# A change to a kernel

A Trainium2 kernel in Tile for eight cores. Each change is traced through the code before it is run; then its result is given, and at the end why.

## The inputs

From the reference program:

~~~python
kernel_name = 'mk_seq_postln_d1_jaxref_r8_d91f28'
~~~

The reference program's inputs, by name, type and shape, before any split over the cores:

~~~text
L0_attn_x: bfloat16 [8, 512, 256]
L0_attn_w_qkv: bfloat16 [256, 768]
L0_attn_w_out: bfloat16 [256, 256]
L0_ffn_gate_w: bfloat16 [16, 256]
L0_ffn_gate_b: bfloat16 [16]
L0_ffn_w1: bfloat16 [16, 176, 256]
L0_ffn_b1: bfloat16 [16, 176]
L0_ffn_w2: bfloat16 [16, 256, 176]
L0_ffn_b2: bfloat16 [16, 256]
L0_ffn_w3: bfloat16 [16, 176, 256]
L0_ffn_b3: bfloat16 [16, 176]
L0_ffn_ws1: bfloat16 [352, 256]
L0_ffn_bs1: bfloat16 [352]
L0_ffn_ws2: bfloat16 [256, 352]
L0_ffn_bs2: bfloat16 [256]
L0_ffn_ws3: bfloat16 [352, 256]
L0_ffn_bs3: bfloat16 [352]
~~~

## The kernel

This version passes the check below.

~~~python
import concourse.bass as bass
import concourse.tile as tile
from concourse import mybir
BF = mybir.dt.bfloat16
F32 = mybir.dt.float32
FH = mybir.dt.float16
AF = mybir.ActivationFunctionType
ALU = mybir.AluOpType
AX = mybir.AxisListType
NT = 25
def input_shard_spec():
    return {"L0_attn_x": (("core_a", "core_b", "hbm"), None, None)}
def kernel(tc, ins, outs):
    nc = tc.nc
    x2 = ins["L0_attn_x"][:, :, :].rearrange("a s d -> (a s) d")
    out = outs[0]
    PE, DVE, ACT, POOL, SP = nc.tensor, nc.vector, nc.scalar, nc.gpsimd, nc.sync
    with tc.sbuf_pool(name="const", bufs=1) as cp, tc.sbuf_pool(name="work", bufs=2) as wk, \
            tc.tile_pool(name="dr", bufs=1, space=bass.MemoryType.DRAM) as dp, \
            tc.psum_pool(name="ps", bufs=1) as ps:
        xT = cp.tile([128, 2, 512], BF, name="xT")
        wq = cp.tile([128, 2, 768], BF, name="wq")
        SP.dma_start_transpose(out=xT[:], in_=x2)
        wqd = ins["L0_attn_w_qkv"][:, :].rearrange("(k p) c -> p k c", p=128)
        ACT.dma_start(out=wq[:, :, 0:512], in_=wqd[:, :, 0:512])
        ACT.dma_start(out=wq[:, :, 512:768], in_=wqd[:, :, 512:768])
        wo = cp.tile([128, 2, 256], BF, name="wo")
        ACT.dma_start(out=wo[:], in_=ins["L0_attn_w_out"][:, :].rearrange("(k p) c -> p k c", p=128))
        bn = cp.tile([128, 128], BF, name="bn")
        b2a = cp.tile([17, 256], BF, name="b2a")
        gb = cp.tile([128, 16], BF, name="gb")
        gwT = cp.tile([128, 2, 16], BF, name="gwT")
        w1T = cp.tile([128, 2, 3168], BF, name="w1T")
        w3T = cp.tile([128, 2, 3168], BF, name="w3T")
        w2T = cp.tile([128, NT, 2, 128], BF, name="w2T")
        w2n = cp.tile([128, 2, 3200], BF, name="w2n")
        wz = cp.tile([128, 512], BF, name="wz")
        DVE.memset(wz[:], 0.0)
        DVE.memset(bn[:], 0.0)
        DVE.memset(w2n[:, :, 3168:3200], 0.0)
        SP.dma_start_transpose(out=gwT[:], in_=ins["L0_ffn_gate_w"][:, :])
        SP.dma_start_transpose(out=w1T[:, :, 0:2816], in_=ins["L0_ffn_w1"][:, :, :].rearrange("e h d -> (e h) d"))
        SP.dma_start_transpose(out=w3T[:, :, 0:2816], in_=ins["L0_ffn_w3"][:, :, :].rearrange("e h d -> (e h) d"))
        SP.dma_start_transpose(out=w1T[:, :, 2816:3168], in_=ins["L0_ffn_ws1"][:, :])
        SP.dma_start_transpose(out=w3T[:, :, 2816:3168], in_=ins["L0_ffn_ws3"][:, :])
        for dt in range(2):
            SP.dma_start(out=w2n[:, dt, 0:2816].rearrange("p (e h) -> p e h", e=16),
                         in_=ins["L0_ffn_w2"][:, dt * 128:dt * 128 + 128, :].rearrange("e d h -> d e h"))
        SP.dma_start(out=w2n[:, :, 2816:3168], in_=ins["L0_ffn_ws2"][:, :].rearrange("(k p) c -> p k c", p=128))
        for dt in range(2):
            SP.dma_start_transpose(out=w2T[:, :, dt, :], in_=w2n[:, dt, :])
        pm = cp.tile([128, 2], F32, name="pm")
        pz = cp.tile([128, 4], F32, name="pz")
        POOL.memset(pz[:], 1.0)
        POOL.affine_select(pz[:], pz[:], [[-32, 4]], ALU.is_ge, 0.0, base=0, channel_multiplier=1)
        POOL.affine_select(pz[:], pz[:], [[32, 4]], ALU.is_ge, 0.0, base=15, channel_multiplier=-1)
        POOL.tensor_tensor(pz[:, 0:2], pz[:, 0:2], pz[:, 2:4], op=ALU.add)
        POOL.tensor_tensor(pm[:, 0:1], pz[:, 0:1], pz[:, 1:2], op=ALU.add)
        POOL.tensor_scalar(pm[:, 1:2], pm[:, 0:1], -1.0, 1.0, op0=ALU.mult, op1=ALU.add)
        ident = cp.tile([128, 128], BF, name="ident")
        POOL.memset(ident[:], 1.0)
        POOL.affine_select(ident[:], ident[:], [[1, 128]], ALU.is_equal, 0.0, base=0, channel_multiplier=-1)
        eb = cp.tile([128, 16], F32, name="eb")
        POOL.memset(eb[:], 2.718281828459045)
        warm = cp.tile([128, 1], F32, name="warm")
        ACT.activation(warm[:], eb[:, 0:1], AF.Exp)
        mhalf = cp.tile([128, 2], F32, name="mhalf")
        POOL.memset(mhalf[:], -0.5)
        for r0, bm, bs in ((0, "L0_ffn_b1", "L0_ffn_bs1"), (32, "L0_ffn_b3", "L0_ffn_bs3")):
            POOL.dma_start(out=bn[r0:r0 + 22, :], in_=ins[bm][:, :].flatten().rearrange("(t p) -> t p", p=128))
            POOL.dma_start(out=bn[r0 + 22:r0 + 24, :], in_=ins[bs][0:256].rearrange("(t p) -> t p", p=128))
            POOL.dma_start(out=bn[r0 + 24:r0 + 25, 0:96], in_=ins[bs][256:352].rearrange("(t p) -> t p", p=96))
        POOL.dma_start(out=gb[:], in_=ins["L0_ffn_gate_b"][:].partition_broadcast(128))
        POOL.dma_start(out=b2a[0:16, :], in_=ins["L0_ffn_b2"][:, :])
        POOL.dma_start(out=b2a[16:17, :], in_=ins["L0_ffn_bs2"][:].rearrange("(o d) -> o d", o=1))
        idh = cp.tile([128, 128], FH, name="idh")
        idf = cp.tile([128, 128], F32, name="idf")
        id2 = cp.tile([128, 2, 256], BF, name="id2")
        def identities():
            DVE.memset(id2[:], 0.0)
            DVE.tensor_copy(idh[:], ident[:])
            DVE.tensor_copy(idf[:], ident[:])
            for k in range(2):
                DVE.tensor_copy(id2[:, k, k * 128:k * 128 + 128], ident[:])
        qT = [cp.tile([128, 2, 256], FH, name=f"qT{i}") for i in range(2)]
        kT = [[cp.tile([128, 2, 256], FH, name=f"kT{i}{par}") for i in range(2)] for par in range(2)]
        vaug = cp.tile([128, 4, 16, 17], FH, name="vaug")
        DVE.memset(vaug[:, :, :, 16:17], 1.0)
        chunks = [(0, 2), (2, 1), (3, 1)]
        NC = len(chunks)
        x1T = [cp.tile([128, 2, 128 * k], BF, name=f"x1T{c}") for c, (_, k) in enumerate(chunks)]
        cwT = [cp.tile([17, 128 * k], BF, name=f"cwT{c}") for c, (_, k) in enumerate(chunks)]
        cB = [cp.tile([128, 22, 128 * k], BF, name=f"cB{c}") for c, (_, k) in enumerate(chunks)]
        mine = [cp.tile([128, k, 256], BF, name=f"mine{c}") for c, (_, k) in enumerate(chunks)]
        every = [cp.tile([128, 8, 256 * k], BF, name=f"every{c}") for c, (_, k) in enumerate(chunks)]
        bT = cp.tile([128, 64], F32, name="bT")
        bh = cp.tile([128, 32], F32, name="bh")
        def kk(hf):
            cs = slice(hf * 256, hf * 256 + 256)
            p = ps.tile([128, 2, 256], F32, name="pk", tag="m")
            for mt in range(2):
                for k in range(2):
                    PE.matmul(p[:, mt, :], lhsT=wq[:, k, 256 + mt * 128:256 + mt * 128 + 128], rhs=xT[:, k, cs],
                              start=(k == 0), stop=(k == 1))
            for par in range(2):
                DVE.tensor_scalar(kT[par][hf][:], p[:], pm[:, par:par + 1], None, op0=ALU.mult)
        def qq(hf):
            cs = slice(hf * 256, hf * 256 + 256)
            p = ps.tile([128, 2, 256], F32, name="pq", tag="h", bufs=2)
            for mt in range(2):
                for k in range(2):
                    PE.matmul(p[:, mt, :], lhsT=wq[:, k, mt * 128:mt * 128 + 128], rhs=xT[:, k, cs],
                              start=(k == 0), stop=(k == 1))
            if hf == 0:
                ACT.activation(qT[hf][:], p[:], AF.Copy)
            else:
                DVE.tensor_copy(qT[hf][:], p[:])
        def vv(hf):
            p = ps.tile([128, 2, 256], F32, name="qv", tag="h", bufs=2)
            for s in range(2):
                j = hf * 2 + s
                for k in range(2):
                    PE.matmul(p[:, s, :], lhsT=xT[:, k, j * 128:j * 128 + 128], rhs=wq[:, k, 512:768],
                              start=(k == 0), stop=(k == 1))
            DVE.tensor_copy(vaug[:, hf * 2:hf * 2 + 2, :, 0:16], p[:].rearrange("p s (h d) -> p s h d", d=16))
        def biases():
            bps = ps.tile([128, 64], BF, name="bps", tag="m")
            PE.transpose(bps[:], bn[0:64, :], ident[0:64, 0:64])
            DVE.tensor_copy(bT[:], bps[:])
            DVE.tensor_scalar(bh[:], bps[:, 0:32], 0.5, None, op0=ALU.mult)
        units = []
        for j in range(4):
            nh = (4, 2, 1, 1)[j]
            for a in range(4 // nh):
                for rp in (0, 2):
                    hs = [[8 * mt + 2 * r + par for mt in range(2) for par in range(2)][a * nh:a * nh + nh] for r in (rp, rp + 1)]
                    units.append((j, hs))
        def score(unit, sp):
            j, hs = unit
            w, nh = (j + 1) * 128, len(hs[0])
            st = sp.tile([128, 2, 512], F32, name="st", tag="st", bufs=2)
            for gi in range(nh):
                for i in range(j + 1):
                    for s in range(2):
                        h = hs[s][gi]
                        r = (h % 8) // 2
                        c = gi * w + i * 128
                        PE.matmul(st[:, s, c:c + 128], lhsT=kT[h % 2][i // 2][r * 32:r * 32 + 32, h // 8, (i % 2) * 128:(i % 2) * 128 + 128],
                                  rhs=qT[j // 2][r * 32:r * 32 + 32, h // 8, (j % 2) * 128:(j % 2) * 128 + 128], start=True, stop=True,
                                  tile_position=(r * 32, 0))
            pt = wk.tile([128, 2, 512], FH, name="pt", bufs=4)
            ACT.activation(pt[:, :, 0:nh * w], st[:, :, 0:nh * w], AF.Exp, scale=0.25)
            dv = pt[:, :, 0:nh * w].rearrange("p s (g w) -> p s g w", g=nh)[:, :, :, j * 128:j * 128 + 128]
            lsel[0] = POOL.affine_select(dv, dv, [[0, 2], [0, nh], [1, 128]], ALU.is_ge, 0.0, base=0, channel_multiplier=-1)
            return pt
        def values(unit, pt, ob):
            j, hs = unit
            o = ob[:, 0:272].rearrange("p (h d) -> p h d", d=17)
            w = (j + 1) * 128
            for s in range(2):
                for gi, h in enumerate(hs[s]):
                    for i in range(j + 1):
                        c = gi * w + i * 128
                        PE.matmul(o[:, h, :], lhsT=pt[:, s, c:c + 128], rhs=vaug[:, i, h, :], start=(i == 0), stop=(i == j))
        def post(j, ob):
            o = ob[:, 0:272].rearrange("p (h d) -> p h d", d=17)
            rs = wk.tile([128, 16], F32, name="rs")
            DVE.reciprocal(rs[:], o[:, :, 16])
            att = wk.tile([128, 256], FH, name="att")
            DVE.tensor_tensor(att[:].rearrange("p (h d) -> p h d", d=16), o[:, :, 0:16],
                              rs[:].unsqueeze(2).to_broadcast([128, 16, 16]), op=ALU.mult)
            c = max(i for i in range(NC) if chunks[i][0] <= j)
            tt = j - chunks[c][0]
            pt_ = ("m", "h", "m", "m")[j]
            tsl = slice(j * 128, j * 128 + 128)
            csl = slice(tt * 128, tt * 128 + 128)
            ap_ = ps.tile([128, 2, 128], FH, name="ap_", tag=pt_, bufs=1 + (pt_ == "h"))
            for k in range(2):
                PE.transpose(ap_[:, k, :], att[:, k * 128:k * 128 + 128], idh[:])
            attT = wk.tile([128, 2, 128], FH, name="attT")
            DVE.tensor_copy(attT[:], ap_[:])
            r1 = ps.tile([128, 256], F32, name="r1", tag=pt_, bufs=1 + (pt_ == "h"))
            for k in range(2):
                PE.matmul(r1[:], lhsT=xT[:, k, tsl], rhs=id2[:, k, :], start=(k == 0), stop=False)
            for k in range(2):
                PE.matmul(r1[:], lhsT=attT[:, k, :], rhs=wo[:, k, :], start=False, stop=(k == 1))
            st6 = wk.tile([128, 6], F32, name="st6")
            mv = wk.tile([128, 2], F32, name="mv")
            DVE.bn_stats(st6[:], r1[:])
            DVE.bn_aggr(mv[:], st6[:])
            DVE.tensor_scalar(mv[:, 1:2], mv[:, 1:2], 1e-5, None, op0=ALU.add)
            POOL.tensor_tensor(mv[:, 1:2], mv[:, 1:2], mhalf[:, 0:1], op=ALU.pow)
            x1 = wk.tile([128, 256], F32, name="x1")
            DVE.tensor_scalar(x1[:], r1[:], mv[:, 0:1], mv[:, 1:2], op0=ALU.subtract, op1=ALU.mult)
            xp = ps.tile([128, 2, 128], F32, name="xp", tag=pt_, bufs=1 + (pt_ == "h"))
            for k in range(2):
                PE.transpose(xp[:, k, :], x1[:, k * 128:k * 128 + 128], idf[:])
            DVE.tensor_copy(x1T[c][:, :, csl], xp[:])
            xlo = wk.tile([128, 2, 128], BF, name="xlo")
            DVE.tensor_tensor(xlo[:], xp[:], x1T[c][:, :, csl], op=ALU.subtract)
            gs = ps.tile([128, 16], F32, name="gs", tag=pt_, bufs=1 + (pt_ == "h"))
            for k in range(2):
                PE.matmul(gs[:], lhsT=x1T[c][:, k, csl], rhs=gwT[:, k, :], start=(k == 0), stop=False)
            for k in range(2):
                PE.matmul(gs[:], lhsT=xlo[:, k, :], rhs=gwT[:, k, :], start=False, stop=(k == 1))
            gm = wk.tile([128, 1], F32, name="gm")
            DVE.tensor_reduce(gm[:], gs[:], axis=AX.X, op=ALU.max, negate=True)
            pr = wk.tile([128, 16], F32, name="pr")
            sm = wk.tile([128, 1], F32, name="sm")
            if j < 3:
                lexp[0] = ACT.activation(pr[:], gs[:], AF.Exp, bias=gm[:], accum_out=sm[:])
            else:
                DVE.tensor_scalar(pr[:], gs[:], gm[:], None, op0=ALU.add)
                POOL.tensor_tensor(pr[:], eb[:], pr[:], op=ALU.pow)
                DVE.tensor_reduce(sm[:], pr[:], axis=AX.X, op=ALU.add)
            DVE.reciprocal(sm[:], sm[:])
            DVE.tensor_scalar(pr[:], pr[:], sm[:], None, op0=ALU.mult)
            bi = wk.tile([128, 16], F32, name="bi")
            DVE.tensor_tensor(bi[:], pr[:], gb[:], op=ALU.add)
            t8 = wk.tile([128, 8], F32, name="t8")
            DVE.max(out=t8[:], in_=bi[:])
            cw = wk.tile([128, 17], F32, name="cw")
            POOL.memset(cw[:, 16:17], 1.0)
            DVE.scalar_tensor_tensor(cw[:, 0:16], bi[:], t8[:, 5:6], pr[:], op0=ALU.is_ge, op1=ALU.mult)
            cps = ps.tile([17, 128], F32, name="cps", tag=pt_, bufs=1 + (pt_ == "h"))
            PE.transpose(cps[:], cw[:], idf[:])
            DVE.tensor_copy(cwT[c][:, tt * 128:tt * 128 + 128], cps[:])
            if tt == chunks[c][1] - 1:
                spread(c)
        def spread(c):
            W = 128 * chunks[c][1]
            cd = dp.tile([176, W], BF, name=f"cd{c}")
            SP.dma_start(out=cd[:].rearrange("(e m) s -> e m s", m=11),
                         in_=cwT[c][0:16, :].unsqueeze(1).to_broadcast([16, 11, W]))
            for q in range(8):
                SP.dma_start(out=cB[c][q * 16:q * 16 + 16, :, :],
                             in_=cd[:].rearrange("(t q) s -> q t s", q=8)[q].partition_broadcast(16))
        order = [22, 23, 24] + list(range(22))
        ybank = {}
        def up(c, n, h, tanh):
            t = order[n]
            M = 96 if t == 24 else 128
            W = 128 * chunks[c][1]
            for s, wT in ((0, w1T), (1, w3T)):
                for k in range(2):
                    PE.matmul(h[0:M, s, 0:W], lhsT=wT[:, k, t * 128:t * 128 + M], rhs=x1T[c][:, k, :],
                              start=(k == 0), stop=(k == 1))
            g = wk.tile([128, 256], BF, name="g", bufs=14)
            a = wk.tile([128, 256], BF, name="a", bufs=4)
            u = g if t >= 22 else wk.tile([128, 256], BF, name="u", bufs=14)
            if tanh:
                v = wk.tile([128, 256], BF, name="v", bufs=2)
                ACT.activation(a[0:M, 0:W], h[0:M, 0, 0:W], AF.Tanh, bias=bh[0:M, t:t + 1], scale=0.5)
                DVE.tensor_scalar(a[0:M, 0:W], a[0:M, 0:W], 0.5, 0.5, op0=ALU.mult, op1=ALU.add)
                DVE.scalar_tensor_tensor(v[0:M, 0:W], h[0:M, 0, 0:W], bT[0:M, t:t + 1], a[0:M, 0:W], op0=ALU.add, op1=ALU.mult)
                a = v
            else:
                i_act = ACT.activation(a[0:M, 0:W], h[0:M, 0, 0:W], AF.Silu, bias=bT[0:M, t:t + 1])
                if lexp[0] is not None:
                    tc.add_manual_dep(i_act.ins, lexp[0].ins.name, mybir.DependencyInfo(
                        mybir.DependencyClass.NoSync, mybir.DependencyReason.DATA), reason="act table")
                    lexp[0] = None
            DVE.scalar_tensor_tensor(u[0:M, 0:W], h[0:M, 1, 0:W], bT[0:M, 32 + t:33 + t], a[0:M, 0:W], op0=ALU.add, op1=ALU.mult)
            if t < 22:
                (POOL if c > 0 and n % 2 else DVE).tensor_tensor(g[:, 0:W], u[:, 0:W], cB[c][:, t, :], op=ALU.mult)
            return (c, n, t, M, g)
        def down(c, n, t, M, g):
            K = chunks[c][1]
            if n == 0:
                ybank[c] = (ypool[0] if c % 2 == 0 else ps).tile([128, 512], F32, name="y", tag="yo"[c % 2])
            y = ybank[c][:].rearrange("p (t d) -> p t d", t=2)
            if n == 0:
                for tt in range(K):
                    ts = slice(tt * 128, tt * 128 + 128)
                    PE.matmul(y[:, tt, :], lhsT=cwT[c][:, ts], rhs=b2a[:], start=(tt == 0), stop=False, skip_group_check=True)
                    for k in range(2):
                        PE.matmul(y[:, tt, :], lhsT=x1T[c][:, k, ts], rhs=id2[:, k, :], start=False, stop=False,
                                  skip_group_check=True)
            for tt in range(K):
                PE.matmul(y[:, tt, :], lhsT=g[0:M, tt * 128:tt * 128 + 128],
                          rhs=w2T[0:M, t, :, :].rearrange("p a b -> p (a b)"), start=False, stop=(n == NT - 1),
                          skip_group_check=True)
            if n < NT - 1:
                return
            mv = wk.tile([128, 2, 2], F32, name="mvb")
            for tt in range(K):
                st6 = wk.tile([128, 6], F32, name="st6b")
                DVE.bn_stats(st6[:], y[:, tt, :])
                DVE.bn_aggr(mv[:, tt, :], st6[:])
            DVE.tensor_scalar(mv[:, 0:K, 1], mv[:, 0:K, 1], 1e-5, None, op0=ALU.add)
            POOL.tensor_tensor(mv[:, 0:K, 1], mv[:, 0:K, 1], mhalf[:, 0:K], op=ALU.pow)
            for tt in range(K):
                DVE.tensor_scalar(mine[c][:, tt, :], y[:, tt, :], mv[:, tt, 0:1], mv[:, tt, 1:2], op0=ALU.subtract, op1=ALU.mult)
        grp = [list(range(8))]
        def send(c):
            with tc.collective(replica_groups=grp, shared_outs=[every[c][:]], sems=1) as cc:
                (recv,) = cc.sems
                inc = cc.remote_dma_broadcast_einops(every[c][:], mine[c][:].rearrange("p t d -> p (t d)"), remote_sem=recv,
                                                     repeat="R p f -> S p R f")
                cc.wait_inc(recv, inc, acquire=[every[c][:]])
            t0, K = chunks[c]
            for tt in range(K):
                for e, r in ((SP, 0), (ACT if c == NC - 1 else SP, 4)):
                    e.dma_start(out=out[r:r + 4, (t0 + tt) * 128:(t0 + tt) * 128 + 128, :].rearrange("r p d -> p r d"),
                                in_=every[c][:, r:r + 4, tt * 256:tt * 256 + 256])
        lsel, lexp, ypool = [None], [None], [None]
        pend, o, gq = [], None, []
        todo = [(c, n) for c in range(NC) for n in range(NT)]
        UP0, TANH = 14, 8
        def flush():
            nonlocal o
            unit, pt = pend.pop(0)
            if o is None:
                o = ps.tile([128, 512], F32, name="o", tag="o")
            values(unit, pt, o)
            if not pend or pend[0][0][0] != unit[0]:
                post(unit[0], o)
                o = None
        sp_order = tc.manual_schedule(engines={mybir.EngineType.SP})
        sp_order.__enter__()
        with tc.psum_pool(name="sp", bufs=1) as sp:
            with tc.manual_schedule(engines={mybir.EngineType.PE, mybir.EngineType.DVE}):
                wp = ps.tile([128, 512], F32, name="wp", tag="o")
                for _ in range(7):
                    PE.matmul(wp[:], lhsT=wz[:, 0:128], rhs=wz[:], start=True, stop=True)
                kk(0)
                qq(0)
                vv(0)
                for n in range(2):
                    pend.append((units[n], score(units[n], sp)))
                kk(1)
                qq(1)
                pend.append((units[2], score(units[2], sp)))
                flush()
                vv(1)
            identities()
            for n, unit in enumerate(units):
                if n < 3:
                    continue
                pend.append((unit, score(unit, sp)))
                if n == 6:
                    biases()
                if len(pend) > 2:
                    flush()
                if n >= UP0 and n - UP0 < TANH:
                    c, m = todo.pop(0)
                    gq.append(up(c, m, ps.tile([128, 2, 256], F32, name="h", tag="h", bufs=2), True))
        while pend:
            flush()
        tc.hold_ready_signals(grp, lsel[0].ins)
        with tc.psum_pool(name="hp", bufs=1) as hp:
            i = 0
            ypool[0] = hp
            while todo:
                c, m = todo.pop(0)
                if i % 5 < 3:
                    h = hp.tile([128, 2, 256], F32, name="h2", tag="h2", bufs=3)
                else:
                    h = ps.tile([128, 2, 256], F32, name="h", tag="h", bufs=2)
                gq.append(up(c, m, h, c == 0 and m < TANH))
                i += 1
                for _ in range(2):
                    if len(gq) > 3:
                        q = gq.pop(0)
                        down(*q)
                        if q[1] == NT - 1:
                            send(q[0])
            for q in gq:
                down(*q)
            send(NC - 1)
        sp_order.__exit__(None, None, None)
~~~

## The check

Each version is built for the chip and then run in the instruction-level simulator with its race detector on. The run must end, and the outputs must be finite and agree with the reference within bounds. A version can fail by a data race, a semaphore race, a deadlock, NaN or inf, wrong values, a read of memory that it has not written, or a refusal by the build. The simulator fills memory that was never written with NaN and refuses most reads of bytes that still belong to an earlier tile. Tile gives a tile its slot at its first write; tiles of one tag take their slots in the order in which the code first writes them, while other ready work may be reordered; a deadlock over slots is found when the kernel is built.

## Change 1, to the kernel above

~~~diff
--- before.py
+++ after.py
@@ -33,22 +33,26 @@
         w1T = cp.tile([128, 2, 3168], BF, name="w1T")
         w3T = cp.tile([128, 2, 3168], BF, name="w3T")
         w2T = cp.tile([128, NT, 2, 128], BF, name="w2T")
-        w2n = cp.tile([128, 2, 3200], BF, name="w2n")
+        w2n = [cp.tile([128, 3200], BF, name=f"w2n{i}") for i in range(2)]
         wz = cp.tile([128, 512], BF, name="wz")
         DVE.memset(wz[:], 0.0)
+        wh = cp.tile([128, 240], FH, name="wh")
+        DVE.memset(wh[:], 0.0)
         DVE.memset(bn[:], 0.0)
-        DVE.memset(w2n[:, :, 3168:3200], 0.0)
+        for dt in range(2):
+            DVE.memset(w2n[dt][:, 3168:3200], 0.0)
         SP.dma_start_transpose(out=gwT[:], in_=ins["L0_ffn_gate_w"][:, :])
         SP.dma_start_transpose(out=w1T[:, :, 0:2816], in_=ins["L0_ffn_w1"][:, :, :].rearrange("e h d -> (e h) d"))
         SP.dma_start_transpose(out=w3T[:, :, 0:2816], in_=ins["L0_ffn_w3"][:, :, :].rearrange("e h d -> (e h) d"))
         SP.dma_start_transpose(out=w1T[:, :, 2816:3168], in_=ins["L0_ffn_ws1"][:, :])
         SP.dma_start_transpose(out=w3T[:, :, 2816:3168], in_=ins["L0_ffn_ws3"][:, :])
         for dt in range(2):
-            SP.dma_start(out=w2n[:, dt, 0:2816].rearrange("p (e h) -> p e h", e=16),
-                         in_=ins["L0_ffn_w2"][:, dt * 128:dt * 128 + 128, :].rearrange("e d h -> d e h"))
-        SP.dma_start(out=w2n[:, :, 2816:3168], in_=ins["L0_ffn_ws2"][:, :].rearrange("(k p) c -> p k c", p=128))
+            ds = slice(dt * 128, dt * 128 + 128)
+            SP.dma_start(out=w2n[dt][:, 2816:3168], in_=ins["L0_ffn_ws2"][ds, :])
+            SP.dma_start(out=w2n[dt][:, 0:2816].rearrange("p (e h) -> p e h", e=16),
+                         in_=ins["L0_ffn_w2"][:, ds, :].rearrange("e d h -> d e h"))
         for dt in range(2):
-            SP.dma_start_transpose(out=w2T[:, :, dt, :], in_=w2n[:, dt, :])
+            SP.dma_start_transpose(out=w2T[:, :, dt, :], in_=w2n[dt][:])
         pm = cp.tile([128, 2], F32, name="pm")
         pz = cp.tile([128, 4], F32, name="pz")
         POOL.memset(pz[:], 1.0)
@@ -60,10 +64,8 @@
         ident = cp.tile([128, 128], BF, name="ident")
         POOL.memset(ident[:], 1.0)
         POOL.affine_select(ident[:], ident[:], [[1, 128]], ALU.is_equal, 0.0, base=0, channel_multiplier=-1)
-        eb = cp.tile([128, 16], F32, name="eb")
-        POOL.memset(eb[:], 2.718281828459045)
         warm = cp.tile([128, 1], F32, name="warm")
-        ACT.activation(warm[:], eb[:, 0:1], AF.Exp)
+        ACT.activation(warm[:], wz[:, 0:1], AF.Exp)
         mhalf = cp.tile([128, 2], F32, name="mhalf")
         POOL.memset(mhalf[:], -0.5)
         for r0, bm, bs in ((0, "L0_ffn_b1", "L0_ffn_bs1"), (32, "L0_ffn_b3", "L0_ffn_bs3")):
@@ -153,8 +155,10 @@
             dv = pt[:, :, 0:nh * w].rearrange("p s (g w) -> p s g w", g=nh)[:, :, :, j * 128:j * 128 + 128]
             lsel[0] = POOL.affine_select(dv, dv, [[0, 2], [0, nh], [1, 128]], ALU.is_ge, 0.0, base=0, channel_multiplier=-1)
             return pt
-        def values(unit, pt, ob):
+        def values(unit, pt, ob, warm, first):
             j, hs = unit
+            for i in range(warm):
+                PE.matmul(ob[:, 272:512], lhsT=pt[:, 0, 0:128], rhs=wh[:, 0:240], start=(first and i == 0), stop=True, skip_group_check=True)
             o = ob[:, 0:272].rearrange("p (h d) -> p h d", d=17)
             w = (j + 1) * 128
             for s in range(2):
@@ -207,12 +211,9 @@
             DVE.tensor_reduce(gm[:], gs[:], axis=AX.X, op=ALU.max, negate=True)
             pr = wk.tile([128, 16], F32, name="pr")
             sm = wk.tile([128, 1], F32, name="sm")
+            ex = ACT.activation(pr[:], gs[:], AF.Exp, bias=gm[:], accum_out=sm[:])
             if j < 3:
-                lexp[0] = ACT.activation(pr[:], gs[:], AF.Exp, bias=gm[:], accum_out=sm[:])
-            else:
-                DVE.tensor_scalar(pr[:], gs[:], gm[:], None, op0=ALU.add)
-                POOL.tensor_tensor(pr[:], eb[:], pr[:], op=ALU.pow)
-                DVE.tensor_reduce(sm[:], pr[:], axis=AX.X, op=ALU.add)
+                lexp[0] = ex
             DVE.reciprocal(sm[:], sm[:])
             DVE.tensor_scalar(pr[:], pr[:], sm[:], None, op0=ALU.mult)
             bi = wk.tile([128, 16], F32, name="bi")
@@ -306,13 +307,14 @@
         lsel, lexp, ypool = [None], [None], [None]
         pend, o, gq = [], None, []
         todo = [(c, n) for c in range(NC) for n in range(NT)]
-        UP0, TANH = 14, 8
-        def flush():
+        UP0, TANH, WARM = 14, 8, 2
+        def flush(warm=0):
             nonlocal o
             unit, pt = pend.pop(0)
-            if o is None:
+            first = o is None
+            if first:
                 o = ps.tile([128, 512], F32, name="o", tag="o")
-            values(unit, pt, o)
+            values(unit, pt, o, warm, first)
             if not pend or pend[0][0][0] != unit[0]:
                 post(unit[0], o)
                 o = None
@@ -331,7 +333,7 @@
                 kk(1)
                 qq(1)
                 pend.append((units[2], score(units[2], sp)))
-                flush()
+                flush(WARM)
                 vv(1)
             identities()
             for n, unit in enumerate(units):
@@ -341,7 +343,7 @@
                 if n == 6:
                     biases()
                 if len(pend) > 2:
-                    flush()
+                    flush(WARM if n < UP0 else 0)
                 if n >= UP0 and n - UP0 < TANH:
                     c, m = todo.pop(0)
                     gq.append(up(c, m, ps.tile([128, 2, 256], F32, name="h", tag="h", bufs=2), True))
~~~

### Trace

1. The hunks in diff order.
 - `w2n` changes from one `[128, 2, 3200]` tile to two `[128, 3200]` tiles. The memsets, the loads and the two transposes into `w2T` are renamed, and the `ws2` load becomes two loads placed first.
 - `wh`, fp16 `[128, 240]`, is added and memset by DVE.
 - `eb` is removed. The warming Exp reads `wz[:, 0:1]`.
 - `values` gains `warm` and `first`. It issues `warm` matmuls into `ob[:, 272:512]`, tag "o".
 - `post` uses the ACT Exp for every j. `lexp[0]` is set only for j < 3.
 - `flush` gains `warm=0`. One call in the manual block passes `WARM`, and the loop passes `WARM if n < UP0 else 0`.

2. Does every byte of each `w2n[dt]` have a writer before the transpose? Columns 3168:3200 come from the memset and 2816:3168 from `ins["L0_ffn_ws2"][ds, :]`, which is [128, 352]. Columns 0:2816 come from the `w2` load, 16 × 176 = 2816. The sum is 3200, which is 25 × 128, so the out `w2T[:, :, dt, :]` matches. The old view `(k p) c -> p k c` put row k*128+p at [p, k], and `ds` for dt = k selects the same rows. Tile orders each transpose after the three writers of its own tile. The two `ws2` reads are plain reads of an input. For transposes in flight together, the Trainium skill's DMA page puts the danger between different streams. All transposes here are issued from SP, which is one stream. Closed.

3. Does any use of `eb` remain? Its readers were the `warm` activation and the `POOL.tensor_tensor(pr[:], eb[:], pr[:], op=ALU.pow)` line, and both are gone. `wz` is memset to 0.0 before the activation, so Exp(0) = 1 is finite, and `warm` is not read elsewhere. The argument `warm` in `values` and `flush` hides the tile only inside those functions. A bf16 SBUF input with an fp32 output is legal on ACT.

4. The new Exp for j = 3: `ex = ACT.activation(pr[:], gs[:], AF.Exp, bias=gm[:], accum_out=sm[:])`. `gm` is the negated maximum, so this gives exp(gs − max) and its row sum, the same quantity as the removed three lines. `pr` and `sm` are written whole by ACT before `DVE.reciprocal(sm[:], sm[:])`. `gs` sits in the "m" bank. DVE reads it for `gm`, then ACT reads it with `bias=gm[:]`, so the two accesses are ordered by data. `cps` of the same tag takes the slot after `gs` is released, which now includes the ACT read. Tile puts all accessors into the release.

5. Can moving this Exp to ACT deadlock? The Exp waits for `gs`, which needs `xlo`, `x1T` and PE work on the "m" slot. None of these waits for a Silu through `lexp`. `lexp[0]` after `post(3)` still holds the j = 2 Exp, and the first Silu gets its NoSync edge after that one, on the same engine and earlier in the code. Silus may be placed before or after the j = 3 Exp. If a Silu stands between, the table is switched back for Exp; the skill's activation page says a pass places a load before each activation that needs one, so this costs time only. `up` tiles use "h" and "h2", not "m", so no slot cycle arises. Closed.

6. The warm matmuls: `PE.matmul(ob[:, 272:512], lhsT=pt[:, 0, 0:128], rhs=wh[:, 0:240], ...)`. K = 128, M = 128, N = 240, both operands fp16 in SBUF, output fp32. The tile is [128, 512] fp32, exactly one 2 KiB bank, so columns 272 to 511 end at its edge. Who wrote `pt[:, 0, 0:128]`? The Exp wrote 0:nh*w, which is 512 for j = 0 and j = 1, and 384 for j = 2, so 128 columns always exist. For j = 0 the block is also the one that `affine_select` rewrites, and Tile tracks that write before the read. `wh` is memset in full before the manual block. Zero times finite values gives 0.

7. Written bits, the sharp question: can a warm matmul destroy a head's partial sum? Unit counts are 2, 4, 8, 8 for j = 0..3, so units 0–1, 2–5, 6–13, 14–21.
 - Unit 0, in the manual block: `first` is true. Warm 0 has start=True, clears the bank's bits and writes 0 into 272:512. Warm 1 has start=False, finds its bits set and adds 0. Head 0 then starts with i = 0, clearing the bank again; each head's group runs from start to stop before the next head.
 - Unit 1, flushed at n = 3: `first` is false, so both warms have start=False. The bits at 272:512 were cleared by the last head's start, so warm 0 overwrites with 0 and warm 1 adds 0. No bit of 0:272 is cleared, and no data there is touched.
 - Middle, unit 6, flushed at n = 8: `first` is true again on a new "o" tile, as for unit 0.
 - Last with warms, unit 11 at n = 13. From n = 14, units 12 onward get 0. Unit 14, the first of j = 3, is flushed at n = 16 with no warm, so the `start` expression is not evaluated, and its heads clear for themselves as they did before.

8. Could the scheduler place a starting warm in the middle of a head's group, outside the manual block? For the first flush of a j, the warm reads `pt` columns written by the Exp and is issued ahead of the heads, whose i = 0 reads are ready no earlier. Dependences are kept at bank level, and two TensorE writes to one bank keep queue order, so the warm stays first. The skill's TensorE page adds that matmuls complete in program order. A later flush's warms carry start=False, so even displaced they would clear nothing. All are full-height matmuls, so no second row tile writes the bank alongside them. Closed.

9. Does the group check object? The warms carry `skip_group_check=True` and `stop=True`. The head groups keep their own start and stop pairs and are not open when a warm is issued.

10. Slot of "o": `wp`, then the j tiles, then `y` for c = 1, each first written in code order. The warm is now the first write of the j = 0, 1 and 2 tiles, on the same engine just ahead of the former first write. `post` reads only columns 0:272, so it does not read 272:512. For j = 3 those columns are never written and never read. The next tile waits for `post`'s reads by release. `y` of c = 1 begins with start=True at tt = 0 and K = 1, so old bits do not matter.

11. Space: +480 bytes for `wh`, −64 for `eb`, and `w2n` unchanged at 12800. The growth is small.

12. Weighing: the riskiest access is the warm write into a bank that holds finished heads. It is closed by `start=(first and i == 0)`, which clears only before any head has been written, and by the disjoint columns. The rest is renaming, or the Exp form already used for j < 3 with its operands checked in step 4. The forecast is a pass.

Verdict before the run: it passes the check (chance of passing: 88 in 100).

### Result

The version passed the check.

## Why change 1 passed

A near version read memory that it had not written, or went out of bounds:

~~~text
concourse.bass_interp.WorkerFailure: Worker process crashed during simulation: 1 (exit code 1), 2 (exit code 1), 3 (exit code 1), 4 (exit code 1), 5 (exit code 1), 6 (exit code 1), 7 (exit code 1), 8 (exit code 1)
Worker 1 raised RuntimeError: Attempt to read data for psum tensor o_274 (id: 10) accessed memory that's potentially conflicting with
- wp_198 (line 324, id: 1)
(The other workers' errors are in this exception's `raised`, and on stderr.)
~~~

From that version to this one:

~~~diff
--- before.py
+++ after.py
@@ -156,8 +156,8 @@
             lsel[0] = POOL.affine_select(dv, dv, [[0, 2], [0, nh], [1, 128]], ALU.is_ge, 0.0, base=0, channel_multiplier=-1)
             return pt
-        def values(unit, pt, ob, warm):
+        def values(unit, pt, ob, warm, first):
             j, hs = unit
-            for _ in range(warm):
-                PE.matmul(ob[:, 272:512], lhsT=pt[:, 0, 0:128], rhs=wh[:, 0:240], start=False, stop=True, skip_group_check=True)
+            for i in range(warm):
+                PE.matmul(ob[:, 272:512], lhsT=pt[:, 0, 0:128], rhs=wh[:, 0:240], start=(first and i == 0), stop=True, skip_group_check=True)
             o = ob[:, 0:272].rearrange("p (h d) -> p h d", d=17)
             w = (j + 1) * 128
@@ -312,7 +312,8 @@
             nonlocal o
             unit, pt = pend.pop(0)
-            if o is None:
+            first = o is None
+            if first:
                 o = ps.tile([128, 512], F32, name="o", tag="o")
-            values(unit, pt, o, warm)
+            values(unit, pt, o, warm, first)
             if not pend or pend[0][0][0] != unit[0]:
                 post(unit[0], o)
~~~

The riskiest new access is the warm matmul, which becomes the first instruction to touch a fresh "o" tile in the bank that `wp` held. In the near version every warm matmul had `start=False`. A matmul without the start flag adds wherever the written bit is set, so it reads the old contents. The seven `wp` matmuls, each `start=True` over all 512 columns, left those bits set. The first warm matmul on the j = 0 tile therefore read columns 272:512 while they still held `wp`'s data, and the simulator refused: the read for `o_274` conflicted "with `wp_198`".

Here `start=(first and i == 0)` makes that first access an overwrite. By the Trainium skill's PSUM page it also clears the bits of the whole bank. At that point no head has been written into the tile, so no partial sum can be lost. Warm matmuls of later flushes into the same tile have `first` false. They clear nothing, and their columns, 272:512, are disjoint from the heads' 0:272. `wh` is memset to zero, `pt[:, 0, 0:128]` is always written, and `post` reads only columns 0:272.

For j = 3 no warm matmul is issued: its first unit is 14, flushed at n = 16, where `WARM if n < UP0 else 0` gives 0.

On a chip. No chip run of this version is shown, and a pass in the simulator leaves that open.

The trace in hindsight. The forecast was right. Step 7 decided it, with step 10's remark that the warm matmul is now the first write of the j = 0, 1 and 2 tiles. Neither says that a first warm matmul with `start=False` would read `wp`'s data; step 7 asks only whether partial sums survive. Step 10's "For j = 3 those columns are never written and never read" holds on recount: unit 14 is flushed at n = 16. Unit counts 2, 4, 8, 8, the flush of unit 1 at n = 3 and of unit 11 at n = 13 recount correctly. Step 8 asserts, without a cited line, that the scheduler keeps the warm first; the pass shows only that no sum was lost in the simulator, since a starting warm placed between two finished heads would also leave the values right.

To carry over. When a matmul is put ahead of the existing first write of a reused PSUM tile, check that it carries the start flag there, and that no later added matmul carries it while sums in that bank are still open.
